# A change to a kernel

A Trainium2 kernel in raw Bass. Each change is traced through the code before it is run; then its result is given, and at the end why.

## The inputs

From the reference program:

~~~python
kernel_name = 'mk_macaron_d1_jaxref_r4_e2ba7e'
~~~

The reference program's inputs, by name, type and shape:

~~~text
L0_attn_x: float32 [8, 512, 256]
L0_attn_Wq: float32 [256, 512]
L0_attn_Wk: float32 [256, 512]
L0_attn_Wv: float32 [256, 512]
L0_attn_betas: float32 [1, 8, 1, 64]
L0_attn_Wo: float32 [512, 256]
L0_ffn_q_w: float32 [256, 256]
L0_ffn_q_b: float32 [256]
L0_ffn_k_w: float32 [256, 128]
L0_ffn_k_b: float32 [128]
L0_ffn_v_w: float32 [256, 128]
L0_ffn_v_b: float32 [128]
L0_ffn_o_w: float32 [256, 256]
L0_ffn_o_b: float32 [256]
L0_ffn_router_w: float32 [256, 8]
L0_ffn_router_b: float32 [8]
L0_ffn_w1: float32 [8, 256, 512]
L0_ffn_b1: float32 [8, 512]
L0_ffn_w2: float32 [8, 512, 256]
L0_ffn_b2: float32 [8, 256]
~~~

## The kernel

This version passes the check below. Parts that the changes do not touch are left out, as marked.

~~~python
from contextlib import ExitStack
import numpy as np
import concourse.bass as bass
from concourse import mybir
from concourse.bass import ds
ALU = mybir.AluOpType
ACT = mybir.ActivationFunctionType
F32 = mybir.dt.float32
BF16 = mybir.dt.bfloat16
I32 = mybir.dt.int32
AX = mybir.AxisListType
P = 128
EPS = 1e-5
def wait(eng, sem, value):
    if not (isinstance(value, int) and value <= 0):
        eng.wait_ge(sem, value)
class Steps:
    def __init__(self, eng, sem, unit, per_unit):
        self.eng, self.sem, self.base, self.per_unit, self.n = eng, sem, unit * per_unit, per_unit, 0
# ... lines 20 to 26 left out
def ln_variance(dve, s, X, stats, mv, ve, T, var_ready, carrier):
# ... lines 28 to 30 left out
    dve.memset(carrier, 0.0)
# ... lines 32 to 48 left out
def attend_and_route(nc, new_sem, tag, nth, x_in, xr_out, xs, bank, ident, tri, w, scratch, routing, dims):
    B, S, D, H, HD, KPH, E, F = dims
# ... lines 51 to 54 left out
    TERMS = [(0, 0), (1, 0), (2, 0), (0, 1), (1, 1), (0, 2)]
    K_MAX = 96
    K_EXP = K_MAX + PARTS
    PV_W = 32
    SC = H * T
    PER_Q = SC // QUARTERS
    GROUPS = SC // HQ
    SCORE_SCALE = 1.0 / float(np.sqrt(KPH))
    OUT_SCALE = 0.5 * 0.3
    START, END = nth * B, (nth + 1) * B
    A_FRONT, A_SCM, A_POST = LN_STEPS + 3, 3 * QUARTERS, T + 22
    PER_UNIT = SC + QUARTERS
    ROWS = 2 * T * 16
    HALF = 2 * len(TERMS) * 16
    q_scr, k_scr, m_scr = scratch
    ROW, CW, start_row = routing["ROW"], routing["CW"], routing["start_row"]
    def max_slot(q):
        return (q + 1) * PER_Q + min(HQ, SC - (q + 1) * PER_Q) + q
    def score_slot(i):
        return i + sum(1 for q in range(QUARTERS) if i >= (q + 1) * PER_Q + HQ)
    with ExitStack() as ctx:
        def sb(name, shape, dt=F32):
            return ctx.enter_context(nc.sbuf_tensor(f"{tag}_{name}", shape, dt))
        def sem(name):
            return new_sem(f"ffn_{name}")
        X, HS, XR = sb("x", [P, T, D]), sb("hs", [P, T, D]), sb("xr", [P, T, D])
        stats = sb("stats", [P, T, 6])
        mv = sb("mv", [P, T, 2])
        ve, sd, rs = sb("ve", [P, T]), sb("sd", [P, T]), sb("rs", [P, T])
        carrier = sb("carrier", [P, 1])
        hsT = sb("hsT", [P, DC, S])
        qf, kf = sb("qf", [P, S]), sb("kf", [P, S])
        qres, kres = sb("qres", [P, S]), sb("kres", [P, S])
        q3, k3 = sb("q3", [P, PARTS, S], BF16), sb("k3", [P, PARTS, S], BF16)
        QS = [sb(f"QS{i}", [K_EXP, H, S], BF16) for i in range(2)]
        KS = [sb(f"KS{i}", [K_EXP, H, S], BF16) for i in range(2)]
        V = [sb(f"V{i}", [P, T, H, PV_W]) for i in range(2)]
        M = sb("M", [P, T, H])
        mres = sb("mres", [P, T, HQ])
        m3 = sb("m3", [P, T, PARTS, HQ], BF16)
        mT = sb("mT", [PARTS * HQ, S], BF16)
        PT = sb("PT", [P, 8, S])
        PVS = sb("PVS", [P, QUARTERS, S])
        rec = sb("rec", [P, T, H])
        AO = sb("AO", [P, T, H * KPH])
        aoT = sb("aoT", [P, S])
        mlaT = sb("mlaT", [P, DC, S])
        NAT = sb("nat", [P, T, D])
        L = sb("L", [P, T, E])
        pr = sb("pr", [P, T, E])
        small = sb("small", [P, T])
        gt, eq = sb("gt", [P, T, E, E]), sb("eq", [P, T, E, E])
        rank = sb("rank", [P, T, E])
        comb = sb("comb", [P, T, E])
        chosen = sb("chosen", [P, T, E], BF16)
        hot, picked = sb("hot", [P, T, 2, E]), sb("picked", [P, T, 2, E])
        row, rows_f, weights = sb("row", [P, T, E]), sb("rows_f", [P, T, 2]), sb("weights", [P, T, 2])
        rows_i = sb("rows_i", [P, T, 2], I32)
        pad_f, pad_i = sb("pad_f", [P, E]), sb("pad_i", [P, E], I32)
        zero_rows = sb("zero_rows", [P, D])
        zero = sb("zero", [P, 1])
        pool_carrier = sb("pool_carrier", [P, 1])
        x_loaded, xr_ready, xr_stored = sem("x_loaded"), sem("xr_ready"), sem("xr_stored")
        var_ready, sd_ready, hs_ready = sem("var_ready"), sem("sd_ready"), sem("hs_ready")
        hsT_filled, hsT_ready = sem("hsT_filled"), sem("hsT_ready")
        q_filled, k_filled, v_filled = sem("q_filled"), sem("k_filled"), sem("v_filled")
        q_ready, k_ready, v_ready = sem("q_ready"), sem("k_ready"), sem("v_ready")
        q3_ready, k3_ready = sem("q3_ready"), sem("k3_ready")
        split_stored, half_loaded = sem("split_stored"), [sem(f"half_loaded{i}") for i in range(2)]
        scm_filled, scm_drained = sem("scm_filled"), sem("scm_drained")
        m3_ready, mT_filled = sem("m3_ready"), sem("mT_filled")
        m_stored, m_loaded = sem("m_stored"), [sem(f"m_loaded{q}") for q in range(QUARTERS)]
        sce_filled, probs_ready = sem("sce_filled"), sem("probs_ready")
        pv_used, pvs_ready = sem("pv_used"), sem("pvs_ready")
        pvT_filled, ao_ready = sem("pvT_filled"), sem("ao_ready")
        aoT_filled, aoT_ready = sem("aoT_filled"), sem("aoT_ready")
        mla_filled, mlaT_ready = sem("mla_filled"), sem("mlaT_ready")
        nat_filled, nat_ready = sem("nat_filled"), sem("nat_ready")
        router_filled, logits_ready, ex_ready = sem("router_filled"), sem("logits_ready"), sem("ex_ready")
        chosen_ready, prefix_filled, rows_ready, rows_stored = (
# ... lines 135 to 141 stand in the diff
        SCE, SIDE, PVB, SCM = bank[0:2], bank[2:4], bank[4:6], bank[6:8]
        def run_turns(eng, turn):
            turn(None, None, START, None)
            turn(None, START, START + 1, None)
            turn(START, START + 1, START + 2, None)
            full = B - 3
            with eng.Fori(0, full // 2) as k:
                for odd in range(2):
                    b = k * 2 + (START + 1 + odd)
                    turn(b, b + 1, b + 2, b - 1, (START + 1 + odd) % 2)
            for b in range(START + 1 + full // 2 * 2, END + 1):
                turn(b if b < END else None, b + 1 if b + 1 < END else None,
                     b + 2 if b + 2 < END else None, b - 1)
        def parity(unit, offset, par):
            if par is not None:
                return (par + offset) % 2
            return unit % 2 if unit is not None else None
        block = ctx.enter_context(nc.Block())
        @block.sync
        def _(sp):
            def load(a):
                sp.dma_start(X[:, :, :], x_in[a - START].rearrange("(t p) d -> p t d", p=P)).then_inc(x_loaded, 16)
            def stack_half(a, half, par, free):
                if free is not None:
                    wait(sp, sce_filled, free)
                if half == 0:
                    sp.wait_ge(split_stored, a * 32 + 32)
                heads = slice(half * H // 2, (half + 1) * H // 2)
                for n, (i, j) in enumerate(TERMS):
                    at = slice(n * KPH, (n + 1) * KPH)
                    for to, source in ((QS[par], q_scr[i]), (KS[par], k_scr[j])):
                        sp.dma_start(to[at, heads, :], source.rearrange("(h k) t -> k h t", k=KPH)[:, heads, :]) \
                          .then_inc(half_loaded[half], 16)
            def maxima(a, q, par):
                sp.wait_ge(scm_drained, a * PER_UNIT + max_slot(q) + 1)
                sp.dma_start(m_scr[q], mT[:, :]).then_inc(m_stored, 16)
                sp.wait_ge(m_stored, (a * QUARTERS + q) * 16 + 16)
                sp.dma_start(QS[par][K_MAX:K_EXP, q * HQ:(q + 1) * HQ, :],
                             m_scr[q].rearrange("(c h) t -> c h t", h=HQ)).then_inc(m_loaded[q], 16)
            def turn(e, s, f, p, par=None):
                par_s, par_f = parity(s, 1, par), parity(f, 0, par)
                if f is not None:
                    sp.wait_ge(xr_ready, f + 1)
                    sp.dma_start(xr_out[f - START].rearrange("(t p) d -> p t d", p=P), XR[:, :, :]).then_inc(xr_stored, 16)
                    wait(sp, half_loaded[1], f * HALF)
                    if not isinstance(f, int) or f + 1 < END:
                        load(f + 1)
                    sp.wait_ge(q3_ready, f + 1)
                    sp.dma_start(q_scr.rearrange("c r t -> r c t"), q3[:, :, :]).then_inc(split_stored, 16)
                    sp.wait_ge(k3_ready, f + 1)
                    sp.dma_start(k_scr.rearrange("c r t -> r c t"), k3[:, :, :]).then_inc(split_stored, 16)
                if s is not None:
                    maxima(s, 0, par_s)
                if f is not None:
                    sp.wait_ge(init, INIT)
                    stack_half(f, 0, par_f, e * SC + SC // 2 if e is not None else None)
                if s is not None:
                    for q in range(1, QUARTERS):
                        maxima(s, q, par_s)
                if f is not None:
                    stack_half(f, 1, par_f, (e + 1) * SC if e is not None else None)
            load(START)
            run_turns(sp, turn)
            sp.wait_ge(xr_stored, 16 * END)
            sp.wait_ge(m_stored, 16 * QUARTERS * END)
            sp.wait_ge(split_stored, 32 * END)
            sp.wait_ge(rows_stored, ROWS * END)
            sp.wait_ge(pads_stored, 16 * E * (nth + 1))
        @block.gpsimd
        def _(pool):
            for i in range(2):
                pool.memset(QS[i][0:K_MAX, :, :], 0.0).then_inc(init, 1)
                pool.memset(KS[i][0:K_MAX, :, :], 0.0).then_inc(init, 1)
                pool.memset(V[i][:, :, :, :], 0.0).then_inc(init, 1)
            pool.memset(zero[:, :], 0.0).then_inc(init, 1)
            pool.memset(zero_rows[:, :], 0.0).then_inc(init, 1)
            for i in range(2):
                pool.wait_ge(init, INIT - 4 + 2 * i)
# ... lines 220 to 225 stand in the diff
                pool.wait_ge(k_ready, a + 1)
                wait(pool, split_stored, a * 32)
                s.own(pool.tensor_tensor(k3[:, 0, :], kf[:, :], nothing, ALU.add))
                s.own(pool.tensor_tensor(kres[:, :], kf[:, :], k3[:, 0, :], ALU.subtract))
                s.own(pool.tensor_tensor(k3[:, 1, :], kres[:, :], nothing, ALU.add))
                pool.tensor_tensor(k3[:, 2, :], kres[:, :], k3[:, 1, :], ALU.subtract).then_inc(k3_ready, 1)
                s.end()
# ... lines 233 to 245 stand in the diff
                if p is not None:
                    send_rows(p)
            pool.wait_ge(init, INIT)
            run_turns(pool, turn)
            pool.wait_ge(pads_ready, nth + 1)
            for e in range(E):
                pool.indirect_dma_start(
                    out=xs, out_offset=bass.IndirectOffsetOnAxis(ap=pad_i[:, e:e + 1], axis=0),
                    in_=zero_rows[:, :], in_offset=None).then_inc(pads_stored, 16)
        @block.scalar
        def _(act):
            def root(a):
                act.wait_ge(var_ready, a + 1)
                act.activation(sd[:, :], ve[:, :], ACT.Sqrt).then_inc(sd_ready, 1)
            def evacuate_hsT(a):
                for c in range(DC):
                    act.wait_ge(hsT_filled, a * DC + c + 1)
                    act.activation(hsT[:, c, :], SIDE[c], ACT.Copy).then_inc(hsT_ready, 1)
            def evacuate_qk(a):
                wait(act, q3_ready, a)
                act.wait_ge(q_filled, a + 1)
                act.activation(qf[:, :], SIDE[0][:, :], ACT.Identity, bias=w["q_bs"][:, 0:1],
                               scale=SCORE_SCALE).then_inc(q_ready, 1)
                wait(act, k3_ready, a)
                act.wait_ge(k_filled, a + 1)
                act.activation(kf[:, :], SIDE[1][:, :], ACT.Identity, bias=w["k_b"][:, 0:1]).then_inc(k_ready, 1)
            def evacuate_aoT(a):
                act.wait_ge(aoT_filled, a + 1)
                act.activation(aoT[:, :], SIDE[0][:, :], ACT.Copy).then_inc(aoT_ready, 1)
            def evacuate_mla(a):
                for c in range(DC):
                    act.wait_ge(mla_filled, a * DC + c + 1)
                    act.activation(mlaT[:, c, :], SIDE[1 - c][:, :], ACT.Identity,
                                   bias=w["o_b"][:, c:c + 1]).then_inc(mlaT_ready, 1)
            def router_exp(a):
                act.wait_ge(logits_ready, a + 1)
                act.activation(L[:, :, :], L[:, :, :], ACT.Exp).then_inc(ex_ready, 1)
            FRONT = {0: root, 2: evacuate_hsT, 3: evacuate_qk}
            POST = {7: evacuate_aoT, 8: evacuate_mla, 11: router_exp}
            def turn(e, s, f, p, par=None):
                for g in range(GROUPS):
                    if e is not None:
                        for i in range(g * HQ, (g + 1) * HQ):
                            act.wait_ge(sce_filled, e * SC + i + 1)
                            wait(act, pv_used, e * SC + i - 7)
                            act.activation(PT[:, i % 8, :], SCE[i % 2][:, :], ACT.Exp).then_inc(probs_ready, 1)
                    if f is not None and g in FRONT:
                        FRONT[g](f)
                    if p is not None and g in POST:
                        POST[g](p)
            act.wait_ge(init, INIT)
            run_turns(act, turn)
        @block.vector
        def _(dve):
            def evacuate_v(a, par):
                wait(dve, pv_used, (a - 1) * SC)
                dve.wait_ge(v_filled, a + 1)
                for t in range(T):
                    last = dve.tensor_tensor(V[par][:, t, :, 0:KPH],
                                             SIDE[1][:, t * P:(t + 1) * P].rearrange("p (h k) -> p h k", k=KPH),
                                             w["v_b"][:, :].rearrange("p (h k) -> p h k", k=KPH), ALU.add)
                last.then_inc(v_ready, 1)
            def variance(a, s):
                dve.wait_ge(x_loaded, a * 16 + 16)
                ln_variance(dve, s, X, stats, mv, ve, T, var_ready, carrier[:, :])
            def normalise(a, s):
                ln_normalise(dve, s, X, HS, mv, ve, sd, rs, T, sd_ready, hs_ready, a)
                wait(dve, xr_stored, a * 16)
                dve.wait_ge(hs_ready, a + 1)
                dve.scalar_tensor_tensor(XR[:, :, :], HS[:, :, :], 0.5, X[:, :, :],
                                         ALU.mult, ALU.add).then_inc(xr_ready, 1)
            def split_q(a, s):
                dve.wait_ge(q_ready, a + 1)
                wait(dve, split_stored, a * 32)
                s.own(dve.tensor_copy(q3[:, 0, :], qf[:, :]))
                s.own(dve.tensor_tensor(qres[:, :], qf[:, :], q3[:, 0, :], ALU.subtract))
                s.own(dve.tensor_copy(q3[:, 1, :], qres[:, :]))
                dve.tensor_tensor(q3[:, 2, :], qres[:, :], q3[:, 1, :], ALU.subtract).then_inc(q3_ready, 1)
            def maximum(a, i):
                n = score_slot(i)
                dve.wait_ge(scm_filled, a * SC + i + 1)
                h, t = i // T, i % T
                dve.tensor_reduce(M[:, t, h:h + 1], SCM[n % 2][:, :], AX.X, ALU.max).then_inc(scm_drained, 1)
            def split_maxima(a, q, s):
                mq = M[:, :, q * HQ:(q + 1) * HQ]
                dve.wait_ge(scm_drained, a * PER_UNIT + score_slot((q + 1) * PER_Q - 1) + 1)
                wait(dve, mT_filled, a * QUARTERS + q)
                s.own(dve.tensor_scalar(m3[:, :, 0, :], mq, -1.0, None, ALU.mult))
                s.own(dve.scalar_tensor_tensor(mres[:, :, :], mq, -1.0, m3[:, :, 0, :], ALU.mult, ALU.subtract))
                s.own(dve.tensor_copy(m3[:, :, 1, :], mres[:, :, :]))
                dve.tensor_tensor(m3[:, :, 2, :], mres[:, :, :], m3[:, :, 1, :], ALU.subtract).then_inc(m3_ready, 1)
            def evacuate_mT(a, q):
                dve.wait_ge(mT_filled, a * QUARTERS + q + 1)
                wait(dve, m_stored, (a * QUARTERS + q) * 16)
                dve.tensor_copy(mT[:, :], SCM[max_slot(q) % 2].bitcast(BF16)[0:PARTS * HQ, 0:S]).then_inc(scm_drained, 1)
            def pv_out(a, q):
                dve.wait_ge(pv_used, a * SC + (q + 1) * PER_Q)
                dve.tensor_copy(PVS[:, q, :], PVB[q % 2][:, :]).then_inc(pvs_ready, 1)
            def divide(ts):
                def piece(a, s):
                    for t in ts:
                        dve.wait_ge(pvT_filled, a * T + t + 1)
                        out = SIDE[t % 2][:, :].rearrange("p (h c) -> p h c", c=PV_W)
                        s.own(dve.reciprocal(rec[:, t, :], out[:, :, KPH]))
                        dve.tensor_tensor(AO[:, t, :].rearrange("p (h k) -> p h k", k=KPH), out[:, :, 0:KPH],
                                          rec[:, t, :].unsqueeze(2).to_broadcast([P, H, KPH]),
# ... lines 352 to 358 stand in the diff
                                      w["o_b_row"][:, :].unsqueeze(1).to_broadcast([P, 2, D]),
                                      ALU.add).then_inc(nat_ready, 1)
            per_token = small[:, :].unsqueeze(2).to_broadcast([P, T, E])
            def logits(a, s):
                dve.wait_ge(router_filled, a + 1)
                s.own(dve.tensor_tensor(L[:, :, :], SIDE[1][:, 0:T * E].rearrange("p (t e) -> p t e", e=E),
                                        w["router_b"][:, :].unsqueeze(1).to_broadcast([P, T, E]), ALU.add))
                s.own(dve.tensor_reduce(small[:, :], L[:, :, :], AX.X, ALU.max))
                dve.tensor_tensor(L[:, :, :], L[:, :, :], per_token, ALU.subtract).then_inc(logits_ready, 1)
            def choose(a, s):
                dve.wait_ge(ex_ready, a + 1)
                s.own(dve.tensor_reduce(small[:, :], L[:, :, :], AX.X, ALU.add))
                s.own(dve.reciprocal(small[:, :], small[:, :]))
                s.own(dve.tensor_tensor(pr[:, :, :], L[:, :, :], per_token, ALU.mult))
                other = pr[:, :, :].unsqueeze(2).to_broadcast([P, T, E, E])
                this = pr[:, :, :].unsqueeze(3).to_broadcast([P, T, E, E])
                dve.tensor_tensor(gt[:, :, :, :], other, this, ALU.is_gt)
                s.own(dve.tensor_tensor(eq[:, :, :, :], other, this, ALU.is_equal))
                s.own(dve.tensor_tensor(eq[:, :, :, :], eq[:, :, :, :],
                                        tri[:, :, :].unsqueeze(1).to_broadcast([P, T, E, E]), ALU.mult))
                s.own(dve.tensor_tensor(gt[:, :, :, :], gt[:, :, :, :], eq[:, :, :, :], ALU.add))
                s.own(dve.tensor_reduce(rank[:, :, :], gt[:, :, :, :], AX.X, ALU.add))
                dve.tensor_scalar(chosen[:, :, :], rank[:, :, :], 1.5, None, ALU.is_lt).then_inc(chosen_ready, 1)
                for n in range(2):
                    dve.tensor_scalar(hot[:, :, n, :], rank[:, :, :], float(n), None, ALU.is_equal)
                s.own(dve.scalar_tensor_tensor(comb[:, :, :], rank[:, :, :], 1.5, pr[:, :, :], ALU.is_lt, ALU.mult))
                s.own(dve.tensor_reduce(small[:, :], comb[:, :, :], AX.X, ALU.add))
                s.own(dve.tensor_scalar(small[:, :], small[:, :], 1e-8, None, ALU.add))
                s.own(dve.reciprocal(small[:, :], small[:, :]))
                s.own(dve.tensor_tensor(comb[:, :, :], comb[:, :, :], per_token, ALU.mult))
                s.own(dve.tensor_tensor(picked[:, :, :, :], hot[:, :, :, :],
                                        comb[:, :, :].unsqueeze(2).to_broadcast([P, T, 2, E]), ALU.mult))
                s.own(dve.tensor_reduce(weights[:, :, :], picked[:, :, :, :], AX.X, ALU.add))
                s.own(dve.tensor_scalar(CW[:, ds((a - START) * T, T), :], weights[:, :, :], OUT_SCALE, None, ALU.mult))
            def place(a, s):
                dve.wait_ge(prefix_filled, a + 1)
                prefix = SIDE[0][:, 0:T * E].rearrange("p (t e) -> p t e", e=E)
                s.own(dve.tensor_tensor(row[:, :, :], prefix,
                                        start_row[:, :].unsqueeze(1).to_broadcast([P, T, E]), ALU.add))
                s.own(dve.tensor_tensor(start_row[:, :], start_row[:, :], SIDE[0][:, T * E:(T + 1) * E], ALU.add))
                s.own(dve.tensor_tensor(picked[:, :, :, :], hot[:, :, :, :],
                                        row[:, :, :].unsqueeze(2).to_broadcast([P, T, 2, E]), ALU.mult))
                s.own(dve.tensor_reduce(rows_f[:, :, :], picked[:, :, :, :], AX.X, ALU.add))
                s.own(dve.tensor_scalar(ROW[:, ds((a - START) * T, T), :], rows_f[:, :, :], 0.0, None, ALU.add))
                dve.tensor_copy(rows_i[:, :, :], rows_f[:, :, :]).then_inc(rows_ready, 1)
            FRONT = {0: variance, 1: normalise, 4: split_q}
            POST = {5: divide((0, 1)), 6: divide((2, 3)), 9: natural, 10: logits, 11: choose, 12: place}
            def turn(e, s, f, p, par=None):
                s_scm = Steps(dve, dve_scm, s, A_SCM) if s is not None else None
                s_front = Steps(dve, dve_front, f, A_FRONT) if f is not None else None
                s_post = Steps(dve, dve_post, p, A_POST) if p is not None else None
                if s is not None:
                    evacuate_v(s, parity(s, 1, par))
                for g in range(GROUPS):
                    if s is not None:
                        for i in range(g * HQ, (g + 1) * HQ):
                            maximum(s, i)
                        if g % HQ == 0 and g >= 1:
                            evacuate_mT(s, g // HQ - 1)
                        if g % HQ == HQ - 1:
                            split_maxima(s, g // HQ, s_scm)
                    if e is not None and g % HQ == HQ - 1 and g >= HQ:
                        pv_out(e, g // HQ - 1)
                    if f is not None and g in FRONT:
                        FRONT[g](f, s_front)
                    if p is not None and g in POST:
                        POST[g](p, s_post)
                if s is not None:
                    evacuate_mT(s, QUARTERS - 1)
                if e is not None:
                    pv_out(e, QUARTERS - 1)
                for steps in (s_scm, s_front, s_post):
                    if steps is not None:
                        steps.end()
            dve.wait_ge(init, INIT)
            s = Steps(dve, dve_pads, nth, 2)
            s.own(dve.tensor_copy(start_row[:, :], w["region"][:, :]))
            run_turns(dve, turn)
            s.own(dve.tensor_tensor(pad_f[:, :], start_row[:, :], w["partition"][:, 0:1].to_broadcast([P, E]), ALU.add))
            dve.tensor_copy(pad_i[:, :], pad_f[:, :]).then_inc(pads_ready, 1)
            s.end()
        @block.tensor
        def _(pe):
            def turn_hs(a, par):
                pe.wait_ge(hs_ready, a + 1)
                wait(pe, v_ready, a)
# ... lines 445 to 515 left out
            def score_for_max(a, i, par):
# ... lines 517 to 519 left out
                wait(pe, scm_drained, a * PER_UNIT + n - 1)
# ... lines 521 to 532 left out
            def score(a, i, par):
# ... lines 534 to 537 left out
                wait(pe, probs_ready, a * SC + i - 1)
                pe.matmul(SCE[i % 2][:, :], KS[par][0:K_EXP, h, t * P:(t + 1) * P], QS[par][0:K_EXP, h, :],
                          start=True, stop=True).then_inc(sce_filled, 1)
            def weigh(a, i, par):
                q, j = divmod(i, PER_Q)
                t, hq = j // HQ, j % HQ
                if j == 0:
                    wait(pe, pvs_ready, a * QUARTERS + q - 1)
# ... lines 546 to 575 left out
def tile_tables(nc, new_sem, tag, nth, w, tri, routing, tokens, E, NT):
# ... lines 577 to 580 left out
    with ExitStack() as ctx:
# ... lines 582 to 589 left out
        expert, first, at = sb("expert", [P, NT]), sb("first", [P, NT]), sb("at", [P, NT])
# ... lines 591 to 593 left out
        def _(dve):
            s = Steps(dve, step, nth, 21)
# ... lines 596 to 626 left out
def experts(nc, new_sem, tag, nth, xs, ys, bank, ident, w, routing, dims, NT):
    B, S, D, H, HD, KPH, E, F = dims
    DC, FC = D // P, F // P
    tables = routing["tables"]
    BASE = nth * NT
    STAGES = 4
    with ExitStack() as ctx:
        def sb(name, shape, dt=F32):
            return ctx.enter_context(nc.sbuf_tensor(f"{tag}_{name}", shape, dt))
        def sem(name):
            return new_sem(f"moe_{name}")
        XN, XT = sb("xn", [P, 2, D]), sb("xT", [P, 2, DC, P])
        Hb, G, GT = sb("hb", [P, 2, F]), sb("g", [P, 2, F]), sb("gT", [P, 2, FC, P])
        Y = sb("y", [P, 2, D])
# ... lines 641 to 643 left out
        y_stored = [sem("y_stored0"), sem("y_stored1")]
        BEFORE = [nth * ((NT + 1) // 2), nth * (NT // 2)]
# ... lines 646 to 660 left out
        def _(sp):
            def load(s, k):
                buf, j = s % 2, k * 2 + s
                at = sp.value_load(tables[0:1, 1, ds(j, 1)], min_val=0, max_val=xs.shape[0] - P)
                wait(sp, xT_filled, j + (BASE - 1))
# ... lines 666 to 670 left out
            for buf in range(2):
                sp.wait_ge(y_stored[buf], 16 * (BEFORE[buf] + (NT + 1 - buf) // 2))
        @block.scalar
        def _(act):
            def slot(s, k):
                if live(s, k, 1):
                    buf, j = (s - 1) % 2, k * 2 + (s - 1)
                    act.wait_ge(h_ready, j + (BASE + 1))
                    wait(act, gT_filled, j + (BASE - 1))
                    act.activation(G[:, buf, :], Hb[:, buf, :], ACT.Gelu).then_inc(g_ready, 1)
                if live(s, k, 2):
                    buf, j = (s - 2) % 2, k * 2 + (s - 2)
                    act.wait_ge(gT_filled, j + (BASE + 1))
                    wait(act, o_filled, j + (BASE - 1))
                    act.activation(GT[:, buf, :, :].rearrange("p f t -> p (f t)"), GB[buf][:, :],
                                   ACT.Copy).then_inc(gT_ready, 1)
                if live(s, k, 3):
                    buf, j = (s - 3) % 2, k * 2 + (s - 3)
                    act.wait_ge(y_ready, j + (BASE + 1))
                    act.dma_start(ys[ds(j * P, P), :], Y[:, buf, :]).then_inc(y_stored[buf], 16)
            run_slots(act, slot)
        @block.vector
        def _(dve):
            def slot(s, k):
                if live(s, k, 0):
                    buf, j = s % 2, k * 2 + s
                    dve.wait_ge(xT_filled, j + (BASE + 1))
                    wait(dve, h_filled, j + (BASE - 1))
                    dve.tensor_copy(XT[:, buf, :, :].rearrange("p c t -> p (c t)"),
                                    XB[buf][:, 0:D]).then_inc(xT_ready, 1)
                if live(s, k, 1):
                    buf, j = (s - 1) % 2, k * 2 + (s - 1)
                    e = dve.value_load(tables[0:1, 0, ds(j, 1)], min_val=0, max_val=E - 1)
                    wait(dve, g_ready, j + (BASE - 1))
                    dve.wait_ge(h_filled, j + (BASE + 1))
                    dve.tensor_tensor(Hb[:, buf, :], HB[buf][:, :], w["b1"][:, ds(e * F, F)], ALU.add).then_inc(h_ready, 1)
                if live(s, k, 3):
                    buf, j = (s - 3) % 2, k * 2 + (s - 3)
                    e = dve.value_load(tables[0:1, 0, ds(j, 1)], min_val=0, max_val=E - 1)
                    dve.wait_ge(o_filled, j + (BASE + 1))
                    wait(dve, y_stored[buf], stored(s - 3, k, buf))
                    dve.tensor_tensor(Y[:, buf, :], OB[buf][:, 0:D], w["b2"][:, ds(e * D, D)], ALU.add).then_inc(y_ready, 1)
            def stored(s, k, buf):
                return (k + ((s - buf) // 2 + BEFORE[buf])) * 16
            run_slots(dve, slot)
        @block.tensor
        def _(pe):
            def slot(s, k):
                if live(s, k, 0):
                    buf, j = s % 2, k * 2 + s
                    pe.wait_ge(x_loaded[buf], (k + ((s - buf) // 2 + BEFORE[buf] + 1)) * 16)
                    wait(pe, xT_ready, j + (BASE - 1))
                    for c in range(DC):
                        last = pe.transpose(XB[buf][:, c * P:(c + 1) * P], XN[:, buf, c * P:(c + 1) * P], ident[:, :])
                    last.then_inc(xT_filled, 1)
                if live(s, k, 1):
                    buf, j = (s - 1) % 2, k * 2 + (s - 1)
                    e = pe.value_load(tables[0:1, 0, ds(j, 1)], min_val=0, max_val=E - 1)
                    wait(pe, h_ready, j + (BASE - 1))
                    pe.wait_ge(xT_ready, j + (BASE + 1))
                    for c in range(DC):
                        last = pe.matmul(HB[buf][:, :], XT[:, buf, c, :], w["w1"][:, ds(e * (DC * F) + c * F, F)],
                                         start=(c == 0), stop=(c == DC - 1))
                    last.then_inc(h_filled, 1)
                if live(s, k, 2):
                    buf, j = (s - 2) % 2, k * 2 + (s - 2)
                    pe.wait_ge(g_ready, j + (BASE + 1))
                    wait(pe, gT_ready, j + (BASE - 1))
                    for f in range(FC):
                        last = pe.transpose(GB[buf][:, f * P:(f + 1) * P], G[:, buf, f * P:(f + 1) * P], ident[:, :])
                    last.then_inc(gT_filled, 1)
                if live(s, k, 3):
                    buf, j = (s - 3) % 2, k * 2 + (s - 3)
                    e = pe.value_load(tables[0:1, 0, ds(j, 1)], min_val=0, max_val=E - 1)
                    wait(pe, y_ready, j + (BASE - 1))
                    pe.wait_ge(gT_ready, j + (BASE + 1))
                    for f in range(FC):
                        last = pe.matmul(OB[buf][:, 0:D], GT[:, buf, f, :], w["w2"][:, ds(e * (FC * D) + f * D, D)],
                                         start=(f == 0), stop=(f == FC - 1))
                    last.then_inc(o_filled, 1)
            run_slots(pe, slot)
def combine(nc, new_sem, tag, nth, xr, ys, x_out, routing, dims):
    B, S, D = dims[0:3]
    T = S // P
    BASE = nth * B
    GATHERED = 2 * T * 16
    IDX, CW = routing["IDX"], routing["CW"]
    with ExitStack() as ctx:
        def sb(name, shape, dt=F32):
            return ctx.enter_context(nc.sbuf_tensor(f"{tag}_{name}", shape, dt))
        def sem(name):
            return new_sem(f"combine_{name}")
        XR = [sb(f"xr{i}", [P, T, D]) for i in range(2)]
        R = [sb(f"rows{i}", [P, T, 2, D]) for i in range(2)]
        Y = [sb(f"y{i}", [P, T, D]) for i in range(2)]
        idx = [sb(f"idx{i}", [P, T, 2], I32) for i in range(2)]
        cw = [sb(f"cw{i}", [P, T, 2]) for i in range(2)]
        zero = sb("zero", [P, 1])
        carrier = sb("carrier", [P, 1])
        Y_carrier = sb("dve_carrier", [P, 1])
        xr_loaded, gathered = [sem("xr_loaded0"), sem("xr_loaded1")], [sem("gathered0"), sem("gathered1")]
        idx_ready, y_ready, y_stored, half_ready = (
            sem("idx_ready"), sem("y_ready"), [sem("y_stored0"), sem("y_stored1")], sem("half_ready"))
        zeroed, carried = sem("zeroed"), sem("carried")
        block = ctx.enter_context(nc.Block())
        @block.sync
        def _(sp):
            def load(k, i):
                b = k * 2 + i
                wait(sp, y_ready, b + (BASE - 1))
                sp.dma_start(XR[i][:, :, :], xr[b].rearrange("(t p) d -> p t d", p=P)).then_inc(xr_loaded[i], 16)
            def store(k, i):
                b = k * 2 + i
                sp.wait_ge(y_ready, b + (BASE + 1))
                sp.dma_start(x_out[b].rearrange("(t p) d -> p t d", p=P), Y[i][:, :, :]).then_inc(y_stored[i], 16)
            load(0, 0)
            load(0, 1)
            with sp.Fori(0, B // 2 - 1) as k:
                for i in range(2):
                    store(k, i)
                    load(k + 1, i)
# ... lines 792 to 806 stand in the diff
                            pool.indirect_dma_start(
                                out=R[i][:, t, n, :], out_offset=None, in_=ys,
                                in_offset=bass.IndirectOffsetOnAxis(ap=idx[i][:, t, n:n + 1], axis=0),
                            ).then_inc(gathered[i], 16)
        @block.vector
        def _(dve):
            def prepare(k, i):
                at = ds((k * 2 + i) * T, T)
                dve.tensor_copy(cw[i][:, :, :], CW[:, at, :])
                dve.tensor_copy(idx[i][:, :, :], IDX[:, at, :]).then_inc(idx_ready, 1)
            def add(k, i):
                b = k * 2 + i
# ... lines 819 to 825 stand in the diff
                                                        Y[i][:, t, :] if n else XR[i][:, t, :], ALU.mult, ALU.add)
                    last.then_inc(half_ready if n == 0 else y_ready, 1)
                    if n == 0:
                        dve.wait_ge(half_ready, b + (BASE + 1))
            prepare(0, 0)
            prepare(0, 1)
            with dve.Fori(0, B // 2 - 1) as k:
                for i in range(2):
                    add(k, i)
                    dve.wait_ge(y_ready, k * 2 + (i + BASE + 1))
                    dve.memset(Y_carrier[:, :], 0.0)
                    prepare(k + 1, i)
            for i in range(2):
                add(B // 2 - 1, i)
def attention_pass(nc, new_sem, tag, x_in, x_out, bank, ident, ident_b, w, B, S, D, H, DK, LSEG):
    T, DC, NSEG, PAIRS = S // P, D // P, S // LSEG, H // 2
    HK = H * DK
    KC = HK // P
    VW = DK + 1
    SCALE = 1.0 / float(np.sqrt(DK))
    QK = 2 * PAIRS
    FRONT, PER_TILE = LN_STEPS, 9
    with ExitStack() as ctx:
        def sb(name, shape, dt=F32):
            return ctx.enter_context(nc.sbuf_tensor(f"{tag}_{name}", shape, dt))
        def sem(name):
            return new_sem(f"{tag}_{name}")
        X, HS, Y = sb("x", [P, T, D]), sb("hs", [P, T, D]), sb("y", [P, T, D])
        stats, mv = sb("stats", [P, T, 6]), sb("mv", [P, T, 2])
        ve, sd, rs = sb("ve", [P, T]), sb("sd", [P, T]), sb("rs", [P, T])
        carrier = sb("carrier", [P, 1])
        hsT = sb("hsT", [P, DC, S])
        qk = sb("qk", [P, QK, S])
        low = sb("low", [P, 2, S])
        ex = sb("ex", [P, 2, S])
        sqk = sb("sqk", [P, QK, S])
        sk = sb("sk", [P, T, HK])
        V = sb("V", [P, T, H, VW])
        MEM = sb("MEM", [P, NSEG, PAIRS, VW])
        SS = sb("SS", [P, 2, H, LSEG])
        mx, rr = sb("mx", [P, H]), sb("rr", [P, H])
        PB = sb("PB", [P, H, P])
        PBT = sb("PBT", [P, H, P])
        rz = sb("rz", [P, 2, PAIRS])
        AM = sb("AM", [P, HK])
        AL = sb("AL", [P, HK])
        AT = sb("AT", [P, HK])
        attT = sb("attT", [P, KC, P])
        x_loaded, y_ready, y_stored = sem("x_loaded"), sem("y_ready"), sem("y_stored")
        var_ready, sd_ready, hs_ready = sem("var_ready"), sem("sd_ready"), sem("hs_ready")
        hsT_filled, hsT_ready = sem("hsT_filled"), sem("hsT_ready")
        qk_filled, qk_ready, low_ready, ex_ready, sqk_ready = (
            sem("qk_filled"), sem("qk_ready"), sem("low_ready"), sem("ex_ready"), sem("sqk_ready"))
        v_filled, v_ready, sk_filled, sk_ready = sem("v_filled"), sem("v_ready"), sem("sk_filled"), sem("sk_ready")
        u_filled, mem_ready = sem("u_filled"), sem("mem_ready")
        s_filled, s_ready, e_ready, pb_ready = sem("s_filled"), sem("s_ready"), sem("e_ready"), sem("pb_ready")
        pbT_filled, pbT_ready = sem("pbT_filled"), sem("pbT_ready")
        l_filled, am_filled, at_ready = sem("l_filled"), sem("am_filled"), sem("at_ready")
        attT_filled, attT_ready, o_filled = sem("attT_filled"), sem("attT_ready"), sem("o_filled")
        dve_front, dve_tile = sem("dve_front"), sem("dve_tile")
        init = sem("init")
        INIT = 4
        RING = bank[2:6]
        block = ctx.enter_context(nc.Block())
        @block.sync
        def _(sp):
            with sp.Fori(0, B) as a:
                sp.dma_start(X[:, :, :], x_in[a].rearrange("(t p) d -> p t d", p=P)).then_inc(x_loaded, 16)
                wait(sp, y_ready, a * T + T)
                sp.dma_start(x_out[a].rearrange("(t p) d -> p t d", p=P), Y[:, :, :]).then_inc(y_stored, 16)
            sp.wait_ge(y_stored, 16 * (B + 1))
        @block.gpsimd
        def _(pool):
            pool.memset(PB[:, :, :], 0.0).then_inc(init, 1)
            pool.memset(Y[:, 0, 0:1], 0.0).then_inc(y_stored, 16)
            pool.memset(V[:, :, :, DK:VW], 1.0).then_inc(init, 1)
            pool.memset(MEM[:, 0, :, 0:DK], 0.0).then_inc(init, 1)
            pool.memset(MEM[:, 0, :, DK:VW], 1.0 / DK).then_inc(init, 1)
        @block.scalar
        def _(act):
            act.wait_ge(init, INIT)
            with act.Fori(0, B) as a:
# ... lines 908 to 938 left out
        def _(dve):
            dve.wait_ge(init, INIT)
            with dve.Fori(0, B) as a:
                s = Steps(dve, dve_front, a, FRONT)
                dve.wait_ge(x_loaded, a * 16 + 16)
                ln_variance(dve, s, X, stats, mv, ve, T, var_ready, carrier[:, :])
# ... lines 945 to 964 left out
                for t in range(T):
# ... lines 966 to 1003 left out
                    if t == 0:
                        dve.wait_ge(y_stored, a * 16 + 16)
                    dve.wait_ge(o_filled, a * T + t + 1)
                    s.own(dve.tensor_copy(Y[:, t, :], bank[5][:, 0:D]))
                    s.own(dve.memset(rz[:, :, 0:1], 0.0))
                    dve.tensor_tensor(Y[:, t, :], Y[:, t, :], X[:, t, :], ALU.add).then_inc(y_ready, 1)
                s.end()
        @block.tensor
        def _(pe):
# ... lines 1013 to 1015 left out
            with pe.Fori(0, B) as a:
# ... lines 1017 to 1098 left out
def macaron(nc, x, Wq, Wk, Wv, betas, Wo, q_w, q_b, k_w, k_b, v_w, v_b, o_w, o_b,
            router_w, router_b, w1, b1, w2, b2, out):
    B, S, D = x.shape
    E, _, F = w1.shape
    H = 16
    LAT = k_w.shape[1]
    KPH, HD = LAT // H, D // H
# ... lines 1106 to 1108 left out
    TOKENS = B * S
    REG = region_rows(TOKENS)
    NT = 2 * TOKENS // P + E - 1
    assert LAT == P and AH * ADK == Wq.shape[1]
    with ExitStack() as ctx:
# ... lines 1114 to 1116 left out
        def sem(name):
            if name not in semaphores:
                semaphores[name] = ctx.enter_context(nc.semaphore(name))
            return semaphores[name]
# ... lines 1121 to 1123 left out
        w = {
# ... lines 1125 to 1132 left out
            "rung": sb("rung", [P, B * S // P + 1]), "tile": sb("tile", [P, NT]),
        }
        x1 = nc.dram_tensor("x1", (B, S, D), F32, kind="Internal").ap()
        x2 = nc.dram_tensor("x2", (B, S, D), F32, kind="Internal").ap()
        xr = nc.dram_tensor("xr", (B, S, D), F32, kind="Internal").ap()
# ... lines 1138 to 1209 left out
        dims = (B, S, D, H, HD, KPH, E, F)
        def ffn(tag, nth, x_in, x_out):
            attend_and_route(nc, sem, tag, nth, x_in, xr, xs, bank, ident, tri, w, scratch, routing, dims)
            tile_tables(nc, sem, tag + "t", nth, w, tri, routing, TOKENS, E, NT)
            with ExitStack() as inner:
# ... lines 1215 to 1217 left out
                with nc.Block() as block:
                    @block.sync
                    def _(sp):
# ... lines 1221 to 1225 left out
                        sp.wait_ge(w2_loaded, 48 * (nth + 1))
                experts(nc, sem, tag + "m", nth, xs, ys, bank, ident, w, routing, dims, NT)
            combine(nc, sem, tag + "c", nth, xr, ys, x_out, routing, dims)
        load_and_make()
        ffn("f1", 0, x, x1)
        with ExitStack() as inner:
# ... lines 1232 to 1258 left out
            attention_pass(nc, sem, "la", x1, x2, bank, ident, w["ident_b"], la, B, S, D, AH, ADK, LSEG)
# ... lines 1260 to 1279 left out
~~~

## The check

Each version is built for the chip and then run in the instruction-level simulator with its race detector on. The run must end, and the outputs must be finite and agree with the reference within bounds. A version can fail by a data race, a semaphore race, a deadlock, NaN or inf, wrong values, a read of memory that it has not written, or a refusal by the build. The simulator fills memory that was never written with NaN and refuses most reads of bytes that still belong to an earlier tile.

## Change 1, to the kernel above

~~~diff
--- before.py
+++ after.py
@@ -135,7 +135,7 @@
             sem("chosen_ready"), sem("prefix_filled"), sem("rows_ready"), sem("rows_stored"))
         pads_ready, pads_stored = sem("pads_ready"), sem("pads_stored")
         dve_front, dve_scm, dve_post, pool_front = sem("dve_front"), sem("dve_scm"), sem("dve_post"), sem("pool_front")
-        dve_pads, carried = sem("dve_pads"), sem("carried")
+        dve_pads, carried, rows_out = sem("dve_pads"), sem("carried"), sem("rows_out")
         init = sem("init")
         N_INIT = 12
         INIT = N_INIT * (nth + 1)
@@ -220,6 +220,9 @@
                 pool.memset(KS[i][K_MAX:K_EXP, :, :], 1.0).then_inc(init, 1)
                 pool.wait_ge(init, INIT - 3 + 2 * i)
                 pool.memset(V[i][:, :, :, KPH:KPH + 1], 1.0).then_inc(init, 1)
+            if nth == 0:
+                pool.memset(pool_carrier[:, :], 0.0).then_inc(carried, 1)
+                pool.memset(NAT[:, 0, 0:1], 0.0).then_inc(rows_out, 1)
             nothing = zero[:, :].to_broadcast([P, S])
             def split_k(a):
                 s = Steps(pool, pool_front, a, 3)
@@ -233,13 +236,16 @@
             def send_rows(a):
                 pool.wait_ge(nat_ready, (a + 1) * 2)
                 pool.wait_ge(rows_ready, a + 1)
-                wait(pool, carried, a)
+                pool.wait_ge(rows_out, a + 1)
                 pool.tensor_tensor(pool_carrier[:, :], zero[:, :], zero[:, :], ALU.add).then_inc(carried, 1)
                 for t in range(T):
                     for n in range(2):
                         pool.indirect_dma_start(
                             out=xs, out_offset=bass.IndirectOffsetOnAxis(ap=rows_i[:, t, n:n + 1], axis=0),
                             in_=NAT[:, t, :], in_offset=None).then_inc(rows_stored, 16)
+                pool.wait_ge(carried, a + 2)
+                pool.wait_ge(rows_stored, (a + 1) * ROWS)
+                pool.tensor_tensor(pool_carrier[:, :], zero[:, :], zero[:, :], ALU.add).then_inc(rows_out, 1)
             def turn(e, s, f, p, par=None):
                 if f is not None:
                     split_k(f)
@@ -352,7 +358,7 @@
                                           ALU.mult).then_inc(ao_ready, 1)
                 return piece
             def natural(a, s):
-                wait(dve, rows_stored, a * ROWS)
+                dve.wait_ge(rows_out, a + 1)
                 for n in range(2):
                     dve.wait_ge(nat_filled, a * 2 + n + 1)
                     dve.tensor_tensor(NAT[:, 2 * n:2 * n + 2, :], SIDE[1 - n][:, :].rearrange("p (t d) -> p t d", d=D),
@@ -792,15 +798,19 @@
             for i in range(2):
                 store(B // 2 - 1, i)
             for i in range(2):
-                sp.wait_ge(y_stored[i], 16 * (BASE + B) // 2)
+                sp.wait_ge(y_stored[i], 16 * ((BASE + B) // 2 + 1))
         @block.gpsimd
         def _(pool):
             pool.memset(zero[:, :], 0.0).then_inc(zeroed, 1)
+            if nth == 0:
+                pool.memset(carrier[:, :], 0.0).then_inc(carried, 1)
+                for i in range(2):
+                    pool.memset(Y[i][:, 0, 0:1], 0.0).then_inc(y_stored[i], 16)
             pool.wait_ge(zeroed, nth + 1)
             with pool.Fori(0, B // 2) as k:
                 for i in range(2):
                     pool.wait_ge(idx_ready, k * 2 + (i + BASE + 1))
-                    pool.wait_ge(carried, k * 2 + (i + BASE))
+                    pool.wait_ge(carried, k * 2 + (i + BASE + 1))
                     pool.tensor_tensor(carrier[:, :], zero[:, :], zero[:, :], ALU.add).then_inc(carried, 1)
                     for t in range(T):
                         for n in range(2):
@@ -819,7 +829,7 @@
                 dve.wait_ge(xr_loaded[i], (k + (BASE // 2 + 1)) * 16)
                 dve.wait_ge(gathered[i], (k + (BASE // 2 + 1)) * GATHERED)
                 dve.wait_ge(idx_ready, b + (BASE + 1))
-                wait(dve, y_stored[i], (k + BASE // 2) * 16)
+                dve.wait_ge(y_stored[i], (k + (BASE // 2 + 1)) * 16)
                 for n in range(2):
                     for t in range(T):
                         last = dve.scalar_tensor_tensor(Y[i][:, t, :], R[i][:, t, n, :], cw[i][:, t, n:n + 1],
~~~

### Trace

1. The diff, in order.
 - Hunk 1: new semaphore `rows_out` (name `ffn_rows_out`) in `attend_and_route`.
 - Hunk 2: when `nth == 0`, Pool memsets `pool_carrier` (+1 on `carried`) and `NAT[:, 0, 0:1]` (+1 on `rows_out`).
 - Hunk 3: `send_rows` waits `rows_out >= a + 1` in place of `carried >= a`. After its scatters it waits `carried >= a + 2` and `rows_stored >= (a + 1) * ROWS`, then rewrites `pool_carrier` with +1 on `rows_out`.
 - Hunk 4: `natural` waits `rows_out >= a + 1` in place of `rows_stored >= a * ROWS`.
 - Hunk 5: in `combine`, the SP tail wait on `y_stored[i]` rises by 16. When `nth == 0`, Pool memsets `carrier` (+1 on `carried`) and `Y[i][:, 0, 0:1]` (+16 on `y_stored[i]`). The Pool wait on `carried` rises by 1.
 - Hunk 6: the `add` wait on `y_stored[i]` rises by 16.

2. Semaphore identity. `sem(name)` in `macaron` keeps a dictionary, so `ffn_carried` and `ffn_rows_out` keep one count over both `ffn` calls, and `combine_carried` is another object. `START = nth * B` makes `a` run 0..B-1 in the first call and B..2B-1 in a second one. A seed given only at `nth == 0` is therefore a permanent offset of 1. About fifty-six `ffn_` semaphores grow by one; with some forty `la_` ones and two smaller groups, the total stays well under the 256 that the Trainium skill's overview gives.

3. `carried` in `send_rows`. Seed: 1. Trip a=0: the first `tensor_tensor` makes it 2, and the wait asks a+2 = 2. Trip a=1: 3 against 3. Last trip of call 0, a=B-1: B+1 against B+1. First trip of call 1, a=B: the count enters at B+1, the add makes B+2, and the wait asks B+2. Only Pool increments it, so no foreign increment can meet the wait.

4. `rows_out`. Seed: 1. a=0 waits for 1 and ends with 2; a=1 waits for 2; a=B-1 waits for B and ends with B+1; a=B waits for B+1. Each value comes from one Pool instruction. Could `natural(a)` pass early? It needs a+1, which is produced only at the end of `send_rows(a-1)`. For a=0 it is produced by the NAT memset, which is exactly the earlier writer of those bytes.

5. `rows_stored`. `ROWS = 2 * T * 16` and each `send_rows` issues T*2 scatters of 16 each, thus exactly ROWS. The wait asks (a+1)*ROWS, the total of every scatter issued so far. The Trainium skill's DMA page warns that two DMAs in flight on one semaphore can fill each other's count; here the threshold equals the sum of everything issued, so nothing later can fill it. The next scatters come behind this wait on the same Pool stream. The count is full only when all eight have landed. SP's closing `ROWS * END` is the same number.

6. Does NAT keep its write-after-read protection? Old path: DVE waited on the DMA count directly. New path: DMA → Pool wait → `tensor_tensor` with +1 on `rows_out` → DVE wait. The increment is attached to an engine instruction issued after the wait, so it cannot fire before the scatters have landed. What of `rows_i`, rewritten by `place` and read by the scatters as offsets? `POST` runs `natural` at 9 and `place` at 12 in the same turn on DVE, so the `rows_out` wait stands in front of `dve.tensor_copy(rows_i...)`. Closed by the order of `POST`.

7. Same-engine overlap on `pool_carrier`. Three writes occur: seed memset, first `tensor_tensor`, closing `tensor_tensor`. The closing one follows `carried >= a + 2`, which the first one raises. The first one of the next batch follows `rows_out >= a + 1`, which the closing one of the previous batch raises. The case left is a=0: the wait there is on the NAT memset's semaphore, while the `pool_carrier` memset raised `carried`. Is that write-after-write open? The NAT memset comes after the carrier memset on Pool's queue. The memory page calls the GpSimd queue strict FIFO, and the GPSIMD page says each core takes instruction N+1 only when its share of N is done. Both memsets cover all 128 partitions, so each core's share of the carrier is done before its NAT share, and completion of the second implies the first. Each core also rewrites only its own partitions with `tensor_tensor`, so the page's cross-core warning does not bite. `pool_carrier` is never read either. The order holds.

8. Could the new inline wait stall Pool into a cycle? `send_rows(p)` is the last thing in Pool's turn. The DMAs it waits for need only `NAT`, `rows_i` and `xs`, all available by then. `split_k` of the next turn starts slightly later; ACT, SP and PE then wait longer, but none of them has to act for the scatters to land. `natural(a)` needs `send_rows(a-1)`, one turn earlier; that needs `nat_ready >= 2a` and `rows_ready >= a`, both from DVE's previous turn. The chain goes strictly back in turns, so no cycle. For a=0 the seed stands before `run_turns`, and it does not use `init`, so `N_INIT = 12` and the `INIT - 4 + 2 * i` thresholds still fit.

9. New operands in hunk 2. Both memsets are Pool writes into SBUF fp32, as Pool may do. `zero`, the source of the closing `tensor_tensor`, is memset and covered by `pool.wait_ge(init, INIT)` before `run_turns`. Before the seed, no printed instruction touches this `NAT`. DVE overwrites `NAT[:, 0, 0:1]` only behind `rows_out >= 1`, so the seed zero cannot survive into a scatter.

10. `combine`, `carried`. Seed 1. Pool waits `k*2 + i + BASE + 1`: (0,0) asks 1, then makes 2; (0,1) asks 2; (1,0) asks 3; the last asks B and leaves B+1. Call 1 with BASE=B asks B+1 first: met by the last increment of call 0. `zero` is guarded by `zeroed >= nth + 1`. The carrier memset raises the very semaphore waited for.

11. `combine`, `y_stored[i]`. Seed 16 each. `add(0, i)` asks 16, which only the memset of that `Y[i]` can give, because the first `store(0, i)` waits for `y_ready`, which `add` raises later. So no mixed increment can meet the wait. `add(1, i)` asks 32 = seed + store 0. The last trip k=B/2-1 asks 16*B/2 = seed + B/2-1 stores. SP's tail asks 16*(B/2+1) = seed + B/2 stores. Call 1: entry at 16*(B/2+1), first wait (0 + B/2 + 1)*16, equal; tail 16*(B+1), equal to the total. A compute instruction with +16 stands in `attention_pass` too (`y_stored`), where sp's `16 * (B + 1)` uses the same offset, so the builder takes the form.

12. `Y[i]` bytes. The memset writes column 0 of t=0, and `add` with n=0 writes all of `Y[i][:, t, :]` from `R` and `XR` before n=1 reads it, behind `half_ready`. The memset's zero is thus overwritten after an ordered wait. `prepare` and the loads of `XR[i]` do not touch `Y`. The `R[i]` reuse still goes through `idx_ready`, raised by `prepare(k + 1, i)` after `y_ready`.

13. Weighing. Every count matches its seed in both calls, the data path is unchanged, and each replaced wait is implied by its replacement. The riskiest new access is the rewrite of `NAT` in `natural` while scatters still read it, and `pool.wait_ge(rows_stored, (a + 1) * ROWS)` ahead of the `rows_out` increment closes it. The residue is a stricter detector view of the Pool seed pair in step 7. The forecast is a pass.

Verdict before the run: it passes the check (chance of passing: 90 in 100).

### Result

The version passed the check.

## Why change 1 passed

A near version failed with a data race:

~~~text
RaceCondition: Serialization hazard (Pool instruction with Q7 core 6 writing SBUF partitions 96-111 then Pool instruction with Q7 core 0 writing SBUF partitions 96-111): the earlier instruction is Pool instruction #25 and engine Pool is only synchronized with Pool instructions through #23 when the current instruction issues; two Q7 cores both reading, or both writing, the same 16 SBUF partitions at the same time can corrupt data and hang the Pool engine (seen on trn2 hardware). Make the Pool engine wait for the earlier instruction's completion before it issues the current one.
Earlier instruction:
[cut]
~~~

From that version to this one (the hunks that bear on the fault; 5 others are left out):

~~~diff
--- before.py
+++ after.py
@@ -216,7 +216,4 @@
             pool.memset(zero[:, :], 0.0).then_inc(init, 1)
             pool.memset(zero_rows[:, :], 0.0).then_inc(init, 1)
-            if nth == 0:
-                pool.memset(pool_carrier[:, :], 0.0).then_inc(carried, 1)
-                pool.memset(NAT[:, 0, 0:1], 0.0).then_inc(rows_stored, 16)
             for i in range(2):
                 pool.wait_ge(init, INIT - 4 + 2 * i)
@@ -224,4 +221,7 @@
                 pool.wait_ge(init, INIT - 3 + 2 * i)
                 pool.memset(V[i][:, :, :, KPH:KPH + 1], 1.0).then_inc(init, 1)
+            if nth == 0:
+                pool.memset(pool_carrier[:, :], 0.0).then_inc(carried, 1)
+                pool.memset(NAT[:, 0, 0:1], 0.0).then_inc(rows_out, 1)
             nothing = zero[:, :].to_broadcast([P, S])
             def split_k(a):
~~~

The place most likely to break is the position of the two seed memsets in Pool's opening sequence. `KS[i][K_MAX:K_EXP, :, :]` starts at partition 96 (`K_MAX = 96`), so there core 0 writes partitions 96-111. A full-height memset writes those same partitions with core 6.

The wait in front of the first such memset, `pool.wait_ge(init, INIT - 4 + 2 * i)`, asks for 8 at `nth == 0`. That is the number of earlier memsets that raise `init`. In the near version the `pool_carrier` and `NAT` memsets stood between `zero_rows` and this wait and raised `carried` and `rows_stored`, so nothing made Pool wait for them.

The message fits: core 6 then core 0 on partitions 96-111, earlier instruction #25, synchronized only through #23. Likely #23 is the `zero_rows` memset, #25 the `NAT` memset and the later one `KS[0][K_MAX:K_EXP]`; the pair is not named. The rule comes from the message.

Here both seeds stand after the loop. `pool.wait_ge(init, INIT - 3 + 2 * i)` asks for 11 at i=1, so the last partition-96 memset has completed before them. The printed Pool compute operands that follow in the same call of `attend_and_route` all start at partition 0, so the core map no longer changes there. The near version's `rows_stored` seed, mixed with scatter increments, was not run apart.

On a chip. No chip run of this version is shown, and a pass in the simulator leaves that open.

The trace in hindsight. The forecast held, but the real hazard was never closed. Step 7 covers only the `pool_carrier` rewrites and notes "Both memsets cover all 128 partitions"; it does not compare them with `KS[i][K_MAX:K_EXP, :, :]`, which starts at 96 and comes before them. Step 8 sees that the seeds do "not use `init`" and draws only the threshold conclusion, while that fact is why their position matters. Step 13 names the `NAT` rewrite as riskiest and misses this.
Step 2 is false in "some forty `la_` ones": the printed `la_` names number 34; its fifty-six `ffn_` semaphores rest on the left-out `QUARTERS` being 4.
The counts in steps 3, 4, 5, 10 and 11 recount correctly. The pass settles, for the checker, the doubt over the seed pair left in step 13.

To carry over. When a Pool memset that raises another semaphore is added to an initialisation sequence, check that no Pool write starting at a different partition, such as 96, stands before or after it on overlapping partitions without a wait or an explicit drain between them that covers the earlier one.
